# A change to a kernel

A Trainium2 kernel in raw Bass. Each change is traced through the code before it is run; then its result is given, and at the end why.

## The inputs

From the reference program:

~~~python
kernel_name = 'mk_seq_preln_d2_jaxref_r8_9f4d85'
~~~

The reference program's inputs, by name, type and shape:

~~~text
L0_attn_hidden_states: float32 [1, 1024, 256]
L0_attn_Wq: float32 [256, 256]
L0_attn_Wk: float32 [256, 256]
L0_attn_Wv: float32 [256, 256]
L0_attn_Wo: float32 [256, 256]
L0_attn_gamma: float32 [16]
L0_attn_beta: float32 [16]
L0_ffn_router_weight: float32 [16, 256]
L0_ffn_e_bias: float32 [16]
L0_ffn_w_up: float32 [16, 256, 128]
L0_ffn_w_down: float32 [16, 128, 256]
L0_ffn_shared_up: float32 [256, 512]
L0_ffn_shared_down: float32 [512, 256]
L1_attn_wq_down: float32 [256, 192]
L1_attn_wq_nope: float32 [192, 2048]
L1_attn_wq_rope: float32 [192, 1024]
L1_attn_wkv_down: float32 [256, 64]
L1_attn_wv_up: float32 [64, 3072]
L1_attn_wk_nope: float32 [64, 2048]
L1_attn_wk_rope: float32 [64, 1024]
L1_attn_wo: float32 [3072, 256]
L1_ffn_gate_w: float32 [704, 256]
L1_ffn_up_w: float32 [704, 256]
L1_ffn_down_w: float32 [256, 704]
L1_ffn_gate_s: float32 [704]
L1_ffn_up_s: float32 [704]
L1_ffn_down_s: float32 [256]
~~~

## The kernel

This version passes the check below. Parts that the changes do not touch are left out, as marked.

~~~python
import numpy as np
import concourse.bass as bass
from concourse import mybir
from contextlib import ExitStack
F32 = mybir.dt.float32
F32R = mybir.dt.float32r
BF16 = mybir.dt.bfloat16
ALU = mybir.AluOpType
ACT = mybir.ActivationFunctionType
AX = mybir.AxisListType
P = 128
T = 1024
NT = T // P
D = 256
NC = D // P
EPS = 1e-5
H0, D0 = 16, 16
SLOTS = 8
NSH = 4
NR = 16
NE = NSH + NR
# ... lines 22 to 24 left out
DN, DR = 128, 64
QR, KVR = 192, 64
DV = DN + DR
SCALE = 1.0 / float(DN + DR) ** 0.5
# ... lines 29 to 32 left out
def build(nc, x, consts, wqkv, wo0, wr, up, down, wd, wqn, wkn, wqr, wkr, wv, wo1, rope, gu, gsus, dnw, ds, out,
          stop_after=99, dbg=None):
    ctx = ExitStack()
    with ctx:
# ... lines 37 to 41 left out
        X, XN, XTH, XTL = place(0, ("X", [P, NT, D], F32), ("XN", [P, NT, D], F32),
                                ("XTH", [P, NC, T], F32R), ("XTL", [P, NC, T], F32R))
        (IDF, IDB, MASKB, CST, STAT, MV, VE, RSTD, HALF, ROPE, WRR, WRH, WRL, RT, CMB, GSUS, DS) = place(
            32, ("IDF", [P, P], F32), ("IDB", [P, P], BF16), ("MASKB", [P, P], BF16), ("CST", [P, 208], F32),
            ("STAT", [P, NT, 6], F32), ("MV", [P, NT, 2], F32), ("VE", [P, 64], F32), ("RSTD", [P, 64], F32),
            ("HALF", [P, 64], F32), ("ROPE", [P, 2, NT, DR], F32), ("WRR", [P, NC, NR], F32),
            ("WRH", [P, NC, NR], F32R), ("WRL", [P, NC, NR], F32R), ("RT", [P, 8, P], F32),
            ("CMB", [P, NT, NE], F32), ("GSUS", [P, 2, NF], F32), ("DS", [P, D], F32))
        Y, SQ, WC, WS, BETAC, BH, BL, ONE = place(
            48, ("Y", [P, NT, 2, H0, D0], F32), ("SQ", [P, 2, 2 * H0, D0], F32), ("WC", [P, NC, 2 * D], F32),
            ("WS", [P, NC * 2 * H0 + 1], F32), ("BETAC", [1, 2, D0], F32), ("BH", [1, 2 * D], F32R),
# ... lines 53 to 56 left out
        SLT, VA = place(108, ("SLT", [P, 2, NT, H0, SLOTS, D0], BF16), ("VA", [P, NT, H0, D0 + 1], F32))
        VS, SD = place(181, ("VS", [P, NT, 2, H0], F32), ("SD", [P, NT, 2, H0], F32))
        AT, VR = place(181, ("AT", [P, 2, 2304], F32), ("VR", [P, 2, NT, D0 + 1], F32))
        (OT4,) = place(16, ("OT4", [P, H0 // 4, T], F32))
        STK = place(88, ("STK", [P, 2, 2, T], BF16))[0]
        (OT0,) = place(108, ("OT0", [P, NC, T], F32))
        UP, DOWN = place(48, ("UP", [P, NE, NC, MI], F32), ("DOWN", [P, NE, D], F32))
# ... lines 64 to 86 left out
        PS = ctx.enter_context(nc.psum_tensor("PS", [P, 8, 512], F32))
        made = {}
        def sem(name):
            if name not in made:
                made[name] = ctx.enter_context(nc.semaphore(name))
            return made[name]
        loads = {}
        def mm3(o, left, right, start=True, stop=True):
            (lh, ll), (rh, rl) = left, right
            nc.tensor.matmul(o, lh, rh, start=start, stop=False)
            nc.tensor.matmul(o, lh, rl, start=False, stop=False)
            return nc.tensor.matmul(o, ll, rh, start=False, stop=stop)
        def f(ap):
            return ap.bitcast(F32)
# ... lines 101 to 114 stand in the diff
                g = slice(2 * j, 2 * j + 2)
                nc.gpsimd.tensor_scalar(VE[:, g], MV[:, g, 1], 1.0, EPS, ALU.mult, ALU.add).then_inc(sem(f"ln{k}_ve"), 1)
                pool.wait_ge(sem(f"ln{k}_ve"), j + 1)
# ... lines 118 to 127 stand in the diff
            pe.wait_ge(sem(f"ln{k}_xn"), 2 * j + 2)
            if j >= 2:
                pe.wait_ge(sem(f"ln{k}_lo"), j - 1)
            bank = PS[:, banks[j % 2], :].rearrange("p (c t) -> p c t", c=NC)
            for i in range(2):
                for c in range(NC):
                    last = nc.tensor.transpose(bank[:, c, i * P:(i + 1) * P],
                                               XN[:, 2 * j + i, c * P:(c + 1) * P], IDF[:, :])
            last.then_inc(sem(f"ln{k}_tr"), 1)
        def ln_act(act, k, banks):
            for j in range(NT // 2):
# ... lines 139 to 151 stand in the diff
            pool.wait_ge(sem(name), value)
            pool.sem_inc(sem("pool_waited"), 1)
        def tile(tt):
            return slice(tt * P, (tt + 1) * P)
        def qk_bank(tt):
            return PS[:, 2 + tt % 6, :]
        BASE = [0, 1, 3, 6]
        NB = 4
        OPS, SPB = 4, (6, 7)
        LN_BANKS = (0, 1)
        def l0_scores(pe, h, p, g):
            for j in range(g + 1):
                n = BASE[g] + j
                if not (isinstance(h, int) and 10 * h + n < NB):
# ... lines 166 to 171 left out
        def l0_stack(pe, h, qk):
            if not (isinstance(h, int) and 2 * h + qk == 0):
                pe.wait_ge(sem("l0_stke"), 2 * h + qk)
            for tt in range(NT):
                last = nc.tensor.matmul(PS[:, SPB[tt // 4], (tt % 4) * P:(tt % 4 + 1) * P],
                                        SLT[:, qk, tt, bass.ds(h, 1), :, :].rearrange("p o s d -> p (o s d)"),
                                        IDB[:, :], start=True, stop=True)
            last.then_inc(sem("l0_stk"), 1)
        def l0_av(pe, h, p, g):
# ... lines 181 to 183 left out
            if not (isinstance(h, int) and h == 0 and g < 2):
                pe.wait_ge(sem("l0_oev"), 4 * h + g - 1)
            at = AT[:, g % 2, 0:2048].rearrange("p (s t) -> p s t", s=8)
            o = PS[0:D0 + 1, OPS + g % 2, 0:256]
# ... lines 188 to 222 left out
        def dve_stack_out(dve, h, p, qk):
            dve.wait_ge(sem("l0_stk"), 2 * h + qk + 1)
            if not (isinstance(h, int) and h < 2):
# ... lines 226 to 228 left out
        def dve_values(dve, h, p):
            if not (isinstance(h, int) and h < 2):
                dve.wait_ge(sem("l0_av"), 4 * (h - 1))
            nc.vector.tensor_copy(VR[:, p], VA[:, :, bass.ds(h, 1), :].rearrange("p t o e -> p t (o e)"))\
                .then_inc(sem("l0_vr"), 1)
        def dve_out(dve, h, r, g):
            dve.wait_ge(sem("l0_av"), 4 * h + g + 1)
            dst = OT4[32 * r:32 * r + D0 + 1, :, :].rearrange("p q t -> p (q t)")
            nc.vector.tensor_copy(dst[:, bass.ds((h - r) * (T // 4) + 256 * g, 256)], PS[0:D0 + 1, OPS + g % 2, 0:256])\
# ... lines 238 to 250 left out
        def loop_heads4(eng, one):
            one(0, 0, first=True)
            with eng.Fori(0, (H0 - 4) // 4) as i:
# ... lines 254 to 256 left out
            one(H0 - 3, 1)
            one(H0 - 2, 2)
            one(H0 - 1, 3, final=True)
        def loop_heads(eng, one):
            one(0, 0, first=True)
            with eng.Fori(0, H0 // 2 - 1) as i:
                one(2 * i + 1, 1)
                one(2 * i + 2, 0)
            one(H0 - 1, 1, final=True)
        def moe_split(pool, e, p):
            if not (isinstance(e, int) and e < 2):
                pool_wait(pool, "m_up", 2 * e - 2)
            src = UP[:, bass.ds(e, 1), :, :].rearrange("p o c i -> p (o c) i")
            nc.gpsimd.tensor_copy(UPH[:, p], src).then_inc(sem("m_hi"), 1)
            pool_wait(pool, "m_hi", 2 * e + 1)
            nc.gpsimd.tensor_tensor(UPL[:, p], src, f(UPH[:, p]), ALU.subtract).then_inc(sem("m_split"), 1)
            if not (isinstance(e, int) and e < 2):
                pool_wait(pool, "m_dn", 4 * e - 4)
            src = DOWN[:, bass.ds(e, 1), :].rearrange("p o d -> p (o d)")
            nc.gpsimd.tensor_copy(DNH[:, p], src).then_inc(sem("m_hi"), 1)
            pool_wait(pool, "m_hi", 2 * e + 2)
            nc.gpsimd.tensor_tensor(DNL[:, p], src, f(DNH[:, p]), ALU.subtract).then_inc(sem("m_dsplit"), 1)
        def moe_up(pe, e, p):
            pe.wait_ge(sem("m_split"), e + 1)
            for n in range(2):
                if not (isinstance(e, int) and e < 2):
                    pe.wait_ge(sem("m_relu"), 2 * (e - 2) + n + 1)
                for c in range(NC):
                    last = mm3(PS[:, 2 * p + n, :], (UPH[:, p, c, :], UPL[:, p, c, :]),
                               xt(c, slice(512 * n, 512 * n + 512)), start=(c == 0), stop=(c == NC - 1))
                last.then_inc(sem("m_up"), 1)
        def moe_down(pe, e, p):
            for b in range(4):
# ... lines 290 to 293 left out
                if not (isinstance(e, int) and e < 1):
                    pe.wait_ge(sem("m_acc"), 8 * (e - 1) + 2 * b + 2)
                for i in range(2):
                    last = mm3(PS[:, 4 + b, 256 * i:256 * i + 256], (AH[:, p, tile(2 * b + i)], AL[:, p, tile(2 * b + i)]),
                               (DNH[:, p, :], DNL[:, p, :]))
                last.then_inc(sem("m_dn"), 1)
        def moe_act(act, e, p):
            for n in range(2):
                act.wait_ge(sem("m_up"), 2 * e + n + 1)
                if not (isinstance(e, int) and e < 1):
                    act.wait_ge(sem("m_al"), 2 * e - 1 + n)
                nc.scalar.activation(RELU[:, n, :], PS[:, 2 * p + n, :], ACT.Relu).then_inc(sem("m_relu"), 1)
                act.wait_ge(sem("m_relu"), 2 * e + n + 1)
                if not (isinstance(e, int) and e < 2):
                    act.wait_ge(sem("m_dn"), 4 * e - 4)
                nc.scalar.activation(AH[:, p, 512 * n:512 * n + 512], RELU[:, n, :], ACT.Square).then_inc(sem("m_ah"), 1)
                act.wait_ge(sem("m_ah"), 2 * e + n + 1)
                nc.scalar.activation(RELU[:, n, :], RELU[:, n, :], ACT.Square).then_inc(sem("m_sq"), 1)
        def moe_lo(dve, e, p):
            for n in range(2):
# ... lines 314 to 330 stand in the diff
            pe.wait_ge(sem("ld_prod"), 64)
            for half in range(2):
                for m, (r0, r1) in enumerate(((0, P), (P, QR))):
                    bank = 2 * m + half
                    for i in range(8):
                        last = nc.tensor.matmul(PS[0:r1 - r0, bank, 64 * i:64 * i + 64], WQN[:, 8 * half + i, r0:r1],
                                                WKN[:, 8 * half + i, :], start=True, stop=True)
                last.then_inc(sem("p_wn"), 1)
            pe.wait_ge(sem("m_acc"), 8 * NE)
# ... lines 340 to 346 left out
        def l1_products_out(act):
            for half in range(2):
                act.wait_ge(sem("p_wn"), half + 1)
                cols = slice(H1 * DR + 512 * half, H1 * DR + 512 * half + 512)
                nc.scalar.copy(WRN[:, 0, cols], PS[:, half, :]).then_inc(sem("wn"), 1)
                nc.scalar.copy(WRN[0:QR - P, 1, cols], PS[0:QR - P, 2 + half, :]).then_inc(sem("wn"), 1)
# ... lines 353 to 356 left out
        LN2_BANKS = (6, 7)
        def l1_latents(pe):
# ... lines 359 to 361 left out
            for n in range(2):
                pe.wait_ge(sem("ln2_lo"), 2 * n + 2)
                for m in range(2):
                    for c in range(NC):
                        last = mm3(PS[:, 2 * m + n, :], (WDH[:, c, tile(m)], WDL[:, c, tile(m)]),
                                   xt(c, slice(512 * n, 512 * n + 512)), start=(c == 0), stop=(c == NC - 1))
                    last.then_inc(sem("lat"), 1)
            for tt in range(NT):
                for c in range(NC):
                    last = mm3(PS[:, 4, tt * KVR:(tt + 1) * KVR], xt(c, tile(tt)),
# ... lines 372 to 394 left out
        def l1_rotate(dve, tt):
            co = ROPE[:, 0, tt, :].unsqueeze(1).to_broadcast([P, H1, DR])
            h = DR // 2
            for name, banks, buf, ready in (("q_rot", (0, 2), TQ, 3 * tt + 1), ("k_rot", (4, 6), TK, 3 * tt + 3)):
# ... lines 399 to 401 left out
                src = PS[:, banks[0]:banks[1], :].rearrange("p b (h d) -> p (b h) d", d=DR)
                a, b = (buf[:, i, :].rearrange("p (h d) -> p h d", d=DR) for i in range(2))
                nc.vector.tensor_tensor(a, src, co, ALU.mult).then_inc(sem(name), 1)
                for j in range(2):
                    si = ROPE[:, 1, tt, j * h:(j + 1) * h].unsqueeze(1).to_broadcast([P, H1, h])
                    nc.vector.tensor_tensor(b[:, :, j * h:(j + 1) * h], src[:, :, (1 - j) * h:(2 - j) * h], si,
                                            ALU.mult).then_inc(sem(name), 1)
        def l1_sums(pool, tt):
# ... lines 410 to 414 left out
            for e, cols in ((0, slice(0, DR)), (1, slice(2 * P - DR, 2 * P))):
                nc.gpsimd.tensor_tensor(dst[:, :, cols], a[:, :, e], b[:, :, e], ALU.add).then_inc(sem("q_sum"), 1)
# ... lines 417 to 419 left out
            nc.gpsimd.tensor_tensor(KTOK[:, tt % 2, :], TK[:, 0, :], TK[:, 1, :], ALU.add).then_inc(sem("k_sum"), 1)
# ... lines 421 to 426 left out
        def l1_transpose(pe, tt):
            pe.wait_ge(sem("q_sum"), 2 * tt + 2)
            pe.wait_ge(sem("q_un"), tt + 1)
            for g in range(6):
# ... lines 431 to 436 left out
                for i in range(4):
                    col = (4 * (g % 4) + i) * P
                    last = nc.tensor.transpose(PS[:, 6 + g % 2, i * P:(i + 1) * P], src[:, tt % 2, col:col + P], IDF[:, :])
                last.then_inc(sem("q_tr" if g < 4 else "k_tr"), 1)
        def l1_transposed(act, tt):
            for g in range(6):
                act.wait_ge(sem("q_tr" if g < 4 else "k_tr"), 4 * tt + g + 1 if g < 4 else 2 * tt + g - 3)
                dst = (QT if g < 4 else KT)[:, 4 * (g % 4):4 * (g % 4) + 4, tile(tt)]
                nc.scalar.activation(dst, PS[:, 6 + g % 2, :].rearrange("p (h t) -> p h t", h=4), ACT.Copy,
                                     scale=SCALE if g < 4 else 1.0).then_inc(sem("qk_t"), 1)
# ... lines 447 to 455 left out
        def back(h, n, k, total):
            if n - k >= 0:
                return h, n - k
            return None if isinstance(h, int) and h == 0 else (h - 1, n - k + total)
# ... lines 460 to 490 left out
        def a_transpose(pe, h, i):
            pe.wait_ge(sem("a_p"), 8 * h + i + 1)
            tt, w = ORDER[i], p_view(i)
            for b in range(1 + tt // 4):
# ... lines 495 to 497 left out
                for sb in range(4 * b, min(tt + 1, 4 * b + 4)):
                    last = nc.tensor.transpose(PS[:, PT_BANKS + n % 2, tile(sb % 4)], w[:, tile(sb)], IDF[:, :])
# ... lines 500 to 529 left out
        def ring_rows(p):
            return slice(0, DR) if p == 0 else slice(DR, P)
        def key_rows(h, p):
            return KT[ring_rows(p), :, :].rearrange("p q t -> p (q t)")[:, bass.ds((h - p) * (T // 2), T)]
        def a_hi(act, h, p, what):
            if not (isinstance(h, int) and h < 2):
                act.wait_ge(sem("a_s"), 8 * (h - 1))
            if what == 0:
                nc.scalar.copy(QH[:, p, :], QT[:, bass.ds(h, 1), :].rearrange("p o t -> p (o t)"))\
# ... lines 539 to 543 left out
        def a_lo(pool, h, p):
            r = ring_rows(p)
            pool_wait(pool, "a_hi", 2 * h + 1)
            nc.gpsimd.tensor_tensor(QL[:, p, :], QT[:, bass.ds(h, 1), :].rearrange("p o t -> p (o t)"),
                                    f(QH[:, p, :]), ALU.subtract).then_inc(sem("a_lo"), 1)
            pool.wait_ge(sem("a_hi"), 2 * h + 2)
            pool_wait(pool, "a_lo", 2 * h + 1)
            nc.gpsimd.tensor_tensor(KL[r, p, :], key_rows(h, p), f(KH[r, p, :]), ALU.subtract).then_inc(sem("a_lo"), 1)
            pool_wait(pool, "a_lo", 2 * h + 2)
        def a_exp(act, h, i):
# ... lines 554 to 556 left out
            col = bass.ds(8 * h + ORDER[i], 1)
            nc.scalar.activation(p_view(i), s_view(i), ACT.Exp, bias=NM[:, col], accum_out=LS[:, col])\
# ... lines 559 to 566 left out
        def a_max(dve, h, i):
            dve.wait_ge(sem("a_s"), 8 * h + i + 1)
            nc.vector.tensor_reduce(NM[:, bass.ds(8 * h + ORDER[i], 1)], s_view(i), axis=AX.X, op=ALU.max, negate=True)\
                .then_inc(sem("a_m"), 1)
        def a_out(dve, h, i, p):
            dve.wait_ge(sem("a_o"), 8 * h + i + 1)
            c = ORDER[i] * P + p * KVR
            nc.vector.tensor_copy(QT[:, bass.ds(h - p, 1), c:c + KVR].rearrange("p o d -> p (o d)"),
# ... lines 575 to 582 left out
        def a_weights_sum(dve, h):
            dve.wait_ge(sem("a_p"), 8 * h + 8)
            nc.vector.reciprocal(RL[:, bass.ds(8 * h, NT)], LS[:, bass.ds(8 * h, NT)]).then_inc(sem("a_rl"), 1)
        def a_normalise(pool, h, p):
            pool_wait(pool, "a_rl", h + 1)
            pool_wait(pool, "a_n", 8 * h + 8)
            o = QT[:, bass.ds(h - p, 1), :].rearrange("p o (t d) -> p (o t) d", d=P)[:, :, p * KVR:(p + 1) * KVR]
            nc.gpsimd.tensor_tensor(o, o, RL[:, bass.ds(8 * h, NT)].unsqueeze(2).to_broadcast([P, NT, KVR]),
                                    ALU.mult).then_inc(sem("a_on"), 1)
        def o1_banks(tt):
            return (0, 1) if tt % 2 == 0 else (4, 5)
        def o1_transpose(pe, tt):
# ... lines 595 to 597 left out
            for q in range(H1 // 2):
                last = nc.tensor.transpose(PS[:, o1_banks(tt)[q // 4], tile(q % 4)],
                                           QT[:, 2 * q, tile(tt)], IDF[:, :])
                if q % 4 == 3:
                    last.then_inc(sem("o1_tr"), 1)
        def o1_project(pe, tt):
            pe.wait_ge(sem("o1_ta"), tt + 1)
            pe.wait_ge(sem("o1_td"), tt + 1)
            if tt >= 2:
                pe.wait_ge(sem("x3"), tt - 1)
# ... lines 608 to 619 left out
        LN3_BANKS = (6, 7)
        def ff_split(pool, k):
# ... lines 622 to 625 left out
            nc.gpsimd.tensor_tensor(GUL[:, k % 2], GU[:, k], f(GUH[:, k % 2]), ALU.subtract).then_inc(sem("ff_w"), 1)
        def ff_up(pe, k):
# ... lines 628 to 630 left out
            for j in range(2):
                for n in range(2):
                    if k == 0:
                        pe.wait_ge(sem("ln3_lo"), 2 * n + 2)
                    for c in range(NC):
                        last = mm3(PS[:, 4 * (k % 2) + 2 * j + n, :],
                                   (GUH[:, k % 2, NC * j + c, :], GUL[:, k % 2, NC * j + c, :]),
                                   xt(c, slice(512 * n, 512 * n + 512)), start=(c == 0), stop=(c == NC - 1))
# ... lines 639 to 641 left out
            return PS[:, b:b + 2, :].rearrange("p b n -> p (b n)")
        def ff_act(act, k):
            act.wait_ge(sem("ff_gu"), k + 1)
            if k >= 2:
                act.wait_ge(sem("ff_h"), k - 1)
            nc.scalar.activation(EX[:, k % 2, :], gu_banks(k, 0), ACT.Silu, scale=GSUS[:, 0, k:k + 1])\
                .then_inc(sem("ff_ex"), 1)
        def ff_gate(dve, k):
# ... lines 650 to 667 stand in the diff
            hi = RT[:, 4, 0:64].rearrange("p (g a) -> p g a", a=2)
            lo = RT[:, 4, 64:128].rearrange("p (g a) -> p g a", a=2)
            V.tensor_tensor(hi, s4[:, :, :, 0], s4[:, :, :, 1], ALU.max)
            step(V.tensor_tensor(lo, s4[:, :, :, 0], s4[:, :, :, 1], ALU.min))
            t1, t2, t3, gs = (RT[:, 5, 32 * k:32 * k + 32] for k in range(4))
            V.tensor_tensor(t1, hi[:, :, 0], hi[:, :, 1], ALU.max)
            V.tensor_tensor(t2, hi[:, :, 0], hi[:, :, 1], ALU.min)
            step(V.tensor_tensor(t3, lo[:, :, 0], lo[:, :, 1], ALU.max))
            step(V.tensor_tensor(t2, t2, t3, ALU.max))
            step(V.tensor_tensor(gs, t1, t2, ALU.add))
            g3 = gs.rearrange("p (t g) -> p t g", g=NGRP)
            other = g3.unsqueeze(2).to_broadcast([P, NT, NGRP, NGRP])
            own = g3.unsqueeze(3).to_broadcast([P, NT, NGRP, NGRP])
            gt = RT[:, 6, :].rearrange("p (t g o) -> p t g o", t=NT, g=NGRP)
            eq = RT[:, 7, :].rearrange("p (t g o) -> p t g o", t=NT, g=NGRP)
            V.tensor_tensor(gt, other, own, ALU.is_gt)
            step(V.tensor_tensor(eq, other, own, ALU.is_equal))
            tri = LTRI.unsqueeze(1).to_broadcast([P, NT, NR])
            step(V.tensor_tensor(RT[:, 7, :].rearrange("p (t e) -> p t e", t=NT),
                                 RT[:, 7, :].rearrange("p (t e) -> p t e", t=NT), tri, ALU.mult))
            step(V.tensor_tensor(RT[:, 6, :], RT[:, 6, :], RT[:, 7, :], ALU.add))
            step(V.reduce_sum(t1, RT[:, 6, :].rearrange("p (g o) -> p g o", o=NGRP), axis=AX.X))
            step(V.tensor_scalar(t1, t1, 1.5, None, ALU.is_lt))
            step(V.tensor_tensor(RT[:, 3, :].rearrange("p (g o) -> p g o", o=4),
                                 RT[:, 2, :].rearrange("p (g o) -> p g o", o=4),
                                 t1.unsqueeze(2).to_broadcast([P, 32, 4]), ALU.mult))
            key = KEY.unsqueeze(1).to_broadcast([P, NT, NR])
            m = RT[:, 4, 0:NT]
            sel = [r3(6), r3(7)]
            for n in range(2):
                step(V.reduce_max(m, ms, axis=AX.X))
                step(V.tensor_tensor(sel[n], ms, m.unsqueeze(2).to_broadcast([P, NT, NR]), ALU.is_equal))
                step(V.tensor_tensor(sel[n], sel[n], key, ALU.mult))
                step(V.reduce_max(m, sel[n], axis=AX.X))
                step(V.tensor_tensor(sel[n], sel[n], m.unsqueeze(2).to_broadcast([P, NT, NR]), ALU.is_equal))
                if n == 0:
                    step(V.scalar_tensor_tensor(out=ms, in0=sel[0], scalar=NEG, in1=ms, op0=ALU.mult, op1=ALU.add))
            step(V.tensor_tensor(sel[0], sel[0], sel[1], ALU.add))
            step(V.tensor_tensor(sc, sc, sel[0], ALU.mult))
            step(V.reduce_sum(m, sc, axis=AX.X))
            step(V.tensor_scalar(m, m, 1e-20, None, ALU.add))
            step(V.reciprocal(m, m))
            step(V.tensor_tensor(CMB[:, :, NSH:NE], sc, m.unsqueeze(2).to_broadcast([P, NT, NR]), ALU.mult))
        @block.sync
        def _(sp):
            def load(name, dst, src):
                sp.dma_start(dst, src).then_inc(sem("ld_" + name), 16)
            for j in range(2):
                load("x", X[:, 4 * j:4 * j + 4, :], x.rearrange("(t p) d -> p t d", p=P)[:, 4 * j:4 * j + 4, :])
# ... lines 717 to 721 left out
            load("ds", DS[:], ds)
# ... lines 723 to 726 left out
            sp.wait_ge(sem("x1"), NT)
# ... lines 728 to 737 left out
            for tt in range(NT):
                sp.wait_ge(sem("y"), tt + 1)
                sp.dma_start(out[tile(tt), :], XN[:, tt, :]).then_inc(sem("stored"), 16)
            sp.wait_ge(sem("stored"), 16 * NT)
        @block.gpsimd
        def _(pool):
            nc.gpsimd.memset(HALF[:], -0.5).then_inc(sem("half"), 1)
            nc.gpsimd.memset(IDF[:], 0.0).then_inc(sem("cst0"), 1)
            nc.gpsimd.memset(IDB[:], 0.0).then_inc(sem("cst0"), 1)
            nc.gpsimd.memset(MASKB[:], 0.0).then_inc(sem("cst0"), 1)
            nc.gpsimd.memset(VA[:, :, :, D0:D0 + 1], 1.0).then_inc(sem("ones"), 1)
            nc.gpsimd.memset(f(ONE[:]), 1.0).then_inc(sem("one"), 1)
            nc.gpsimd.memset(CMB[:, :, 0:NSH], 1.0).then_inc(sem("ones"), 1)
            pool.wait_ge(sem("cst0"), 3)
            for m in (IDF, IDB):
# ... lines 753 to 759 left out
            for g in range(4):
                pool.wait_ge(sem("l0_p1"), 2 * g + 2)
                for qk in range(2):
                    z = Y[:, 2 * g:2 * g + 2, qk]
                    nc.gpsimd.tensor_tensor(z, z, SLT[:, qk, 2 * g:2 * g + 2, :, 0, :], ALU.subtract)\
# ... lines 765 to 769 left out
            pool.wait_ge(sem("x1"), NT)
            moe_split(pool, 0, 0)
            moe_split(pool, 1, 1)
            with pool.Fori(1, NE // 2) as i:
                moe_split(pool, 2 * i, 0)
                moe_split(pool, 2 * i + 1, 1)
            pool.wait_ge(sem("m_dsplit"), NE)
# ... lines 777 to 795 left out
        def _(act):
# ... lines 797 to 801 left out
            nc.scalar.copy(BH[:], BETAC[:].unsqueeze(1).to_broadcast([1, H0, 2, D0])).then_inc(sem("beta_hi"), 1)
            act.wait_ge(sem("ld_wr"), 16)
            nc.scalar.copy(WRH[:], WRR[:]).then_inc(sem("wr_hi"), 1)
            ln_act(act, 0, LN_BANKS)
            for tt in range(NT):
# ... lines 807 to 809 left out
                nc.scalar.activation(SQ[:, tt % 2], qk_bank(tt).rearrange("p (n d) -> p n d", d=D0), ACT.Square)\
                    .then_inc(sem("l0_csq"), 1)
                nc.scalar.copy(VA[:, tt, :, 0:D0], PS[:, tt % 2, 0:D].rearrange("p (h d) -> p h d", h=H0))\
                    .then_inc(sem("l0_v"), 1)
                if tt % 2:
                    r = slice(tt - 1, tt + 1)
                    act.wait_ge(sem("l0_vs"), tt + 1)
                    nc.scalar.activation(SD[:, r, 0, :], VS[:, r, 0, :], ACT.Sqrt, scale=1.0).then_inc(sem("l0_sd"), 1)
                    nc.scalar.activation(SD[:, r, 1, :], VS[:, r, 1, :], ACT.Sqrt, scale=1.0 / D0)\
# ... lines 819 to 822 left out
                    nc.scalar.copy(SLT[:, qk, 2 * g:2 * g + 2, :, 0, :], Y[:, 2 * g:2 * g + 2, qk]).then_inc(sem("l0_p1"), 1)
            for g in range(4):
                act.wait_ge(sem("l0_r1"), 2 * g + 2)
                for qk, s in ((0, 1), (1, 3)):
                    nc.scalar.copy(SLT[:, qk, 2 * g:2 * g + 2, :, s, :], Y[:, 2 * g:2 * g + 2, qk]).then_inc(sem("l0_p2"), 1)
            loop_heads4(act, lambda h, r, first=False, **kw: act_head(act, h, r % 2, first))
            for j in range(4):
                act.wait_ge(sem("l0_ot"), j + 1)
                bank = PS[:, 6 + j % 2, :].rearrange("p (c t) -> p c t", c=NC)
# ... lines 832 to 838 stand in the diff
                moe_act(act, 2 * i, 0)
                moe_act(act, 2 * i + 1, 1)
            act.wait_ge(sem("ld_wd"), 16)
            nc.scalar.copy(WDH[:], WDR[:]).then_inc(sem("wd_hi"), 1)
            l1_products_out(act)
            ln_act(act, 2, LN2_BANKS)
            for n in range(2):
                act.wait_ge(sem("lat"), 2 * n + 1)
# ... lines 847 to 869 left out
            ln_act(act, 3, LN3_BANKS)
# ... lines 871 to 874 left out
        def _(dve):
            def x_loaded(tt):
# ... lines 877 to 880 left out
            wc = WC[:].rearrange("p c (n d) -> p c n d", d=D0)
            ws = WS[:, 0:NC * 2 * H0].rearrange("p (c n) -> p c n", c=NC)
            nc.vector.tensor_tensor(wc, WQR[:, :, 0:2 * D].rearrange("p c (n d) -> p c n d", d=D0),
                                    GAMMA.unsqueeze(1).unsqueeze(1).to_broadcast([P, NC, 2 * H0, D0]), ALU.mult)\
                .then_inc(sem("wc"), 1)
            nc.vector.reduce_sum(WS[0:1, NC * 2 * H0:NC * 2 * H0 + 1], BETA[0:1, :], axis=AX.X).then_inc(sem("betac"), 1)
            dve.wait_ge(sem("wc"), 1)
            nc.vector.reduce_sum(ws, wc, axis=AX.X).then_inc(sem("wc"), 1)
            dve.wait_ge(sem("betac"), 1)
            for q in range(2):
                nc.vector.scalar_tensor_tensor(
                    out=BETAC[:, q, :], in0=WS[0:1, NC * 2 * H0:NC * 2 * H0 + 1].to_broadcast([1, D0]),
                    scalar=-1.0 / D0, in1=BETA[0:1, :], op0=ALU.mult, op1=ALU.add).then_inc(sem("betac"), 1)
# ... lines 894 to 901 stand in the diff
                .then_inc(sem("wq_lo"), 1)
            dve.wait_ge(sem("beta_hi"), 1)
            nc.vector.tensor_tensor(BL[:].rearrange("p (h q d) -> p h q d", q=2, d=D0),
                                    BETAC[:].unsqueeze(1).to_broadcast([1, H0, 2, D0]),
                                    f(BH[:]).rearrange("p (h q d) -> p h q d", q=2, d=D0), ALU.subtract)\
# ... lines 907 to 913 stand in the diff
                    nc.vector.reduce_sum(VS[:, tt], SQ[:, tt % 2], axis=AX.X).then_inc(sem("l0_vr0"), 1)
                    dve.wait_ge(sem("l0_vr0"), tt + 1)
                    nc.vector.tensor_tensor(VS[:, tt], VS[:, tt], CST[:, 80:112].rearrange("p (q h) -> p q h", q=2),
                                            ALU.add).then_inc(sem("l0_vs"), 1)
                r = slice(2 * j, 2 * j + 2)
                dve.wait_ge(sem("l0_sd"), 2 * j + 2)
                nc.vector.reciprocal(SD[:, r], SD[:, r]).then_inc(sem("l0_rs"), 1)
                dve.wait_ge(sem("l0_rs"), j + 1)
                for tt in (2 * j, 2 * j + 1):
                    nc.vector.tensor_tensor(Y[:, tt].rearrange("p q h d -> p (q h) d"),
                                            qk_bank(tt).rearrange("p (n d) -> p n d", d=D0),
                                            SD[:, tt].rearrange("p q h -> p (q h)").unsqueeze(2)
                                            .to_broadcast([P, 2 * H0, D0]), ALU.mult).then_inc(sem("l0_z"), 1)
            for g in range(4):
                r = slice(2 * g, 2 * g + 2)
                dve.wait_ge(sem("l0_p2"), 2 * g + 2)
                nc.vector.tensor_tensor(SLT[:, 0, r, :, 2, :], Y[:, r, 0], SLT[:, 0, r, :, 1, :], ALU.subtract)\
                    .then_inc(sem("l0_p3"), 1)
                nc.vector.tensor_tensor(SLT[:, 1, r, :, 6, :], Y[:, r, 1], SLT[:, 1, r, :, 3, :], ALU.subtract)\
# ... lines 933 to 936 left out
                nc.vector.tensor_copy(th(k[:, :, :, 1:3]), th(k[:, :, :, 0:1]).to_broadcast([P, 32, 2, D0]))
                nc.vector.tensor_copy(th(k[:, :, :, 4:6]), th(k[:, :, :, 3:4]).to_broadcast([P, 32, 2, D0]))
                nc.vector.tensor_copy(th(q[:, :, :, 6:8]), th(q[:, :, :, 0:2]))
                dve.wait_ge(sem("l0_p3"), 2 * g + 2)
                nc.vector.tensor_copy(th(k[:, :, :, 7:8]), th(k[:, :, :, 6:7]))
                nc.vector.tensor_copy(th(q[:, :, :, 3:6]), th(q[:, :, :, 0:3])).then_inc(sem("l0_slots"), 1)
            dve_stack_out(dve, 0, 0, 0)
            dve_stack_out(dve, 0, 0, 1)
# ... lines 945 to 982 stand in the diff
            dve.wait_ge(sem("ld_rope"), 16)
            for tt in range(NT):
                l1_rotate(dve, tt)
            dve.wait_ge(sem("k_hi"), 1)
            nc.vector.tensor_tensor(KL[P - KVR:P, 0, :], LT[P - KVR:P, 1, :], f(KH[P - KVR:P, 0, :]), ALU.subtract)\
                .then_inc(sem("k_lo"), 1)
            dve.wait_ge(sem("k_hi"), 2)
            nc.vector.tensor_tensor(KL[0:KVR, 1, :], PB[0:KVR, 0, :], f(KH[0:KVR, 1, :]), ALU.subtract)\
                .then_inc(sem("k_lo"), 1)
            def one(h, p, first=False, final=False):
                for i in range(NT):
                    dve_unit(dve, h, p, i)
                    if i == 2 and not first:
                        a_weights_sum(dve, h - 1)
            loop_heads(dve, one)
            for i in range(NT - 3, NT):
                a_group_out(dve, H1 - 1, i, 0)
                a_out(dve, H1 - 1, i - 1, 1)
# ... lines 1001 to 1014 stand in the diff
            for tt in range(NT):
                dve.wait_ge(sem("ff_y"), tt + 1)
                nc.vector.tensor_tensor(XN[:, tt], PS[:, tt, 0:D], DS[:], ALU.mult).then_inc(sem("y_ds"), 1)
                dve.wait_ge(sem("y_ds"), tt + 1)
                nc.vector.tensor_tensor(XN[:, tt], XN[:, tt], X[:, tt], ALU.add).then_inc(sem("y"), 1)
        @block.tensor
        def _(pe):
            pe.wait_ge(sem("ident"), 3)
            for j in range(4):
                ln_pe(pe, 0, LN_BANKS, j)
# ... lines 1025 to 1027 left out
            for tt in range(NT):
# ... lines 1029 to 1033 left out
                for c in range(NC):
                    mm3(qk_bank(tt), xt(c, tile(tt)), (WQH[:, c, 0:2 * D], WQL[:, c, 0:2 * D]), start=(c == 0),
# ... lines 1036 to 1039 left out
                for c in range(NC):
                    last = mm3(PS[:, tt % 2, 0:D], xt(c, tile(tt)), (WQH[:, c, 2 * D:], WQL[:, c, 2 * D:]),
# ... lines 1042 to 1050 left out
            l0_av(pe, H0 - 1, 1, 3)
            pe.wait_ge(sem("l0_oev"), 4 * H0)
            for tt in range(NT):
                if tt >= 4:
                    pe.wait_ge(sem("l0_on"), tt - 3)
                for q in range(H0 // 4):
                    last = nc.tensor.transpose(PS[:, tt % 4, q * P:(q + 1) * P], OT4[:, q, tile(tt)], IDF[:, :])
                last.then_inc(sem("l0_tok"), 1)
            for j in range(4):
                pe.wait_ge(sem("l0_on"), 2 * j + 2)
                if j >= 2:
                    pe.wait_ge(sem("l0_oT"), j - 1)
                bank = PS[:, 6 + j % 2, :].rearrange("p (c t) -> p c t", c=NC)
                for i in range(2):
                    for c in range(NC):
                        last = nc.tensor.transpose(bank[:, c, i * P:(i + 1) * P],
                                                   XN[:, 2 * j + i, c * P:(c + 1) * P], IDF[:, :])
                last.then_inc(sem("l0_ot"), 1)
            pe.wait_ge(sem("ld_wo0"), 16)
            for tt in range(NT):
                pe.wait_ge(sem("l0_oT"), tt // 2 + 1)
                if tt >= 2:
                    pe.wait_ge(sem("x1"), tt - 1)
                for c in range(NC):
# ... lines 1075 to 1098 stand in the diff
                if j == 0:
                    pe.wait_ge(sem("w2"), 4)
                ln_pe(pe, 2, LN2_BANKS, j)
            l1_latents(pe)
            pe.wait_ge(sem("ld_wrn"), 32)
            pe.wait_ge(sem("wn0"), 1)
            for tt in range(NT):
                l1_project(pe, tt)
                if tt:
# ... lines 1108 to 1113 left out
                    pe_unit(pe, h, p, i)
            loop_heads(pe, one)
            for i in range(NT - 3, NT):
                a_transpose(pe, H1 - 1, i)
                a_values(pe, H1 - 1, i - 1)
            a_values(pe, H1 - 1, NT - 1)
            pe.wait_ge(sem("a_on"), H1)
            o1_transpose(pe, 0)
            for tt in range(NT):
# ... lines 1123 to 1130 stand in the diff
            pe.wait_ge(sem("ld_dnw"), 16)
            for tt in range(NT):
                for k in range(NF):
                    last = nc.tensor.matmul(PS[:, tt, 0:D], HT[:, k, tile(tt)], DNW[:, k, :],
                                            start=(k == 0), stop=(k == NF - 1))
                last.then_inc(sem("ff_y"), 1)
def rope_tables():
    inv = 1.0 / (np.float32(10000.0) ** (np.arange(0, DR, 2, dtype=np.float32) / np.float32(DR)))
# ... lines 1139 to 1142 left out
def layout(i):
# ... lines 1144 to 1150 left out
    cst[:, 80:96], cst[:, 96:112] = EPS * D0, EPS * D0
# ... lines 1152 to 1156 left out
    up = np.concatenate([i["L0_ffn_shared_up"].reshape(D, NSH, MI).transpose(1, 0, 2), i["L0_ffn_w_up"]], 0)
    a["up"] = up.reshape(NE, NC, P, MI).transpose(2, 0, 1, 3)
    down = np.concatenate([i["L0_ffn_shared_down"].reshape(NSH, MI, D), i["L0_ffn_w_down"]], 0)
# ... lines 1160 to 1187 left out
    a["ds"] = np.broadcast_to(i["L1_ffn_down_s"], (P, D))
# ... lines 1189 to 1202 left out
~~~

## The check

Each version is built for the chip and then run in the instruction-level simulator with its race detector on. The run must end, and the outputs must be finite and agree with the reference within bounds. A version can fail by a data race, a semaphore race, a deadlock, NaN or inf, wrong values, a read of memory that it has not written, or a refusal by the build. The simulator fills memory that was never written with NaN and refuses most reads of bytes that still belong to an earlier tile.

## Change 1, to the kernel above

~~~diff
--- before.py
+++ after.py
@@ -101,14 +101,13 @@
         GAMMA, BETA = CST[:, 0:16], CST[:, 16:32]
         EBIAS, KEY, LTRI = CST[:, 32:48], CST[:, 48:64], CST[:, 64:80]
         block = ctx.enter_context(nc.Block())
-        def ln_dve_stats(dve, k, x_ready):
-            for tt in range(NT):
+        def ln_dve_stats(dve, k, x_ready, j):
+            for tt in (2 * j, 2 * j + 1):
                 x_ready(tt)
                 nc.vector.bn_stats(STAT[:, tt, :], X[:, tt, :]).then_inc(sem(f"ln{k}_stat"), 1)
-                if tt % 2:
-                    for t2 in (tt - 1, tt):
-                        dve.wait_ge(sem(f"ln{k}_stat"), t2 + 1)
-                        nc.vector.bn_aggr(MV[:, t2, :], STAT[:, t2, :]).then_inc(sem(f"ln{k}_var"), 1)
+            for tt in (2 * j, 2 * j + 1):
+                dve.wait_ge(sem(f"ln{k}_stat"), tt + 1)
+                nc.vector.bn_aggr(MV[:, tt, :], STAT[:, tt, :]).then_inc(sem(f"ln{k}_var"), 1)
         def ln_pool(pool, k):
             for j in range(NT // 2):
                 pool.wait_ge(sem(f"ln{k}_var"), 2 * j + 2)
@@ -118,10 +117,9 @@
                 if k == 0 and j == 0:
                     pool.wait_ge(sem("half"), 1)
                 nc.gpsimd.tensor_tensor(RSTD[:, g], VE[:, g], HALF[:, g], ALU.pow).then_inc(sem(f"ln{k}_rstd"), 1)
-        def ln_dve_norm(dve, k):
-            for tt in range(NT):
-                if tt % 2 == 0:
-                    dve.wait_ge(sem(f"ln{k}_rstd"), tt // 2 + 1)
+        def ln_dve_norm(dve, k, j):
+            dve.wait_ge(sem(f"ln{k}_rstd"), j + 1)
+            for tt in (2 * j, 2 * j + 1):
                 nc.vector.tensor_scalar(XN[:, tt, :], X[:, tt, :], MV[:, tt, 0:1], RSTD[:, tt:tt + 1],
                                         ALU.subtract, ALU.mult).then_inc(sem(f"ln{k}_xn"), 1)
         def ln_pe(pe, k, banks, j):
@@ -139,13 +137,20 @@
                 act.wait_ge(sem(f"ln{k}_tr"), j + 1)
                 bank = PS[:, banks[j % 2], :].rearrange("p (c t) -> p c t", c=NC)
                 nc.scalar.copy(XTH[:, :, 256 * j:256 * j + 256], bank).then_inc(sem(f"ln{k}_hi"), 1)
-        def ln_dve_lo(dve, k, banks):
-            for j in range(NT // 2):
-                dve.wait_ge(sem(f"ln{k}_hi"), j + 1)
-                bank = PS[:, banks[j % 2], :].rearrange("p (c t) -> p c t", c=NC)
-                cols = slice(256 * j, 256 * j + 256)
-                nc.vector.tensor_tensor(XTL[:, :, cols], bank, f(XTH[:, :, cols]), ALU.subtract)\
-                    .then_inc(sem(f"ln{k}_lo"), 1)
+        def ln_dve_lo(dve, k, banks, j):
+            dve.wait_ge(sem(f"ln{k}_hi"), j + 1)
+            bank = PS[:, banks[j % 2], :].rearrange("p (c t) -> p c t", c=NC)
+            cols = slice(256 * j, 256 * j + 256)
+            nc.vector.tensor_tensor(XTL[:, :, cols], bank, f(XTH[:, :, cols]), ALU.subtract)\
+                .then_inc(sem(f"ln{k}_lo"), 1)
+        def ln_dve(dve, k, banks, x_ready):
+            for j in range(NT // 2 + 2):
+                if j < NT // 2:
+                    ln_dve_stats(dve, k, x_ready, j)
+                if 1 <= j <= NT // 2:
+                    ln_dve_norm(dve, k, j - 1)
+                if j >= 2:
+                    ln_dve_lo(dve, k, banks, j - 2)
         def xt(c, cols):
             return XTH[:, c, cols], XTL[:, c, cols]
         def pool_wait(pool, name, value):
@@ -314,17 +319,19 @@
                 dve.wait_ge(sem("m_sq"), 2 * e + n + 1)
                 nc.vector.tensor_tensor(AL[:, p, 512 * n:512 * n + 512], RELU[:, n, :],
                                         f(AH[:, p, 512 * n:512 * n + 512]), ALU.subtract).then_inc(sem("m_al"), 1)
+        def moe_acc_bank(dve, e, b):
+            dve.wait_ge(sem("m_dn"), 4 * e + b + 1)
+            for i in range(2):
+                tt = 2 * b + i
+                if not (isinstance(e, int) and e < 1):
+                    dve.wait_ge(sem("m_acc"), 8 * (e - 1) + tt + 1)
+                nc.vector.scalar_tensor_tensor(
+                    out=X[:, tt, :], in0=PS[:, 4 + b, 256 * i:256 * i + 256],
+                    scalar=CMB[:, tt, bass.ds(e, 1)], in1=X[:, tt, :], op0=ALU.mult, op1=ALU.add)\
+                    .then_inc(sem("m_acc"), 1)
         def moe_acc(dve, e):
             for b in range(4):
-                dve.wait_ge(sem("m_dn"), 4 * e + b + 1)
-                for i in range(2):
-                    tt = 2 * b + i
-                    if not (isinstance(e, int) and e < 1):
-                        dve.wait_ge(sem("m_acc"), 8 * (e - 1) + tt + 1)
-                    nc.vector.scalar_tensor_tensor(
-                        out=X[:, tt, :], in0=PS[:, 4 + b, 256 * i:256 * i + 256],
-                        scalar=CMB[:, tt, bass.ds(e, 1)], in1=X[:, tt, :], op0=ALU.mult, op1=ALU.add)\
-                        .then_inc(sem("m_acc"), 1)
+                moe_acc_bank(dve, e, b)
         def grab(bank, n, rows=slice(0, P)):
             return PS[rows, bank, 0:n]
         def l1_products(pe):
@@ -650,18 +657,20 @@
             dve.wait_ge(sem("ff_ex"), k + 1)
             nc.vector.scalar_tensor_tensor(out=HT[:, k, :], in0=gu_banks(k, 1), scalar=GSUS[:, 1, k:k + 1],
                                            in1=EX[:, k % 2, :], op0=ALU.mult, op1=ALU.mult).then_inc(sem("ff_h"), 1)
-        def router(dve):
+        def router(dve, between):
             count = [0]
             def step(ins):
                 count[0] += 1
                 ins.then_inc(sem("rt"), 1)
+                if count[0] in between:
+                    between[count[0]]()
                 dve.wait_ge(sem("rt"), count[0])
             def r3(i):
                 return RT[:, i, :].rearrange("p (t e) -> p t e", t=NT)
-            ex, sc, s, ms = r3(0), r3(1), r3(2), r3(3)
+            sc, s, ms = r3(1), r3(2), r3(3)
             V = nc.vector
-            dve.wait_ge(sem("rt_exp"), 1)
-            step(V.tensor_scalar(sc, ex, 1.0, None, ALU.add))
+            dve.wait_ge(sem("rt_tok"), 1)
+            step(V.tensor_scalar(RT[:, 1, :], PS[:, 6, 0:P], 1.0, None, ALU.add))
             step(V.reciprocal(sc, sc))
             step(V.tensor_tensor(s, sc, EBIAS.unsqueeze(1).to_broadcast([P, NT, NR]), ALU.add))
             s4 = RT[:, 2, :].rearrange("p (g a b) -> p g a b", a=2, b=2)
@@ -832,7 +841,8 @@
                 nc.scalar.copy(OT0[:, :, 256 * j:256 * j + 256], bank).then_inc(sem("l0_oT"), 1)
             ln_act(act, 1, LN_BANKS)
             act.wait_ge(sem("logits"), 1)
-            nc.scalar.activation(RT[:, 0, :], PS[:, 4, 0:P], ACT.Exp, scale=-1.0).then_inc(sem("rt_exp"), 1)
+            nc.scalar.activation(RT[0:NR].rearrange("p a b -> p (a b)"), PS[0:NR, 4:6, :].rearrange("p b n -> p (b n)"),
+                                 ACT.Exp, scale=-1.0).then_inc(sem("rt_exp"), 1)
             moe_act(act, 0, 0)
             moe_act(act, 1, 1)
             with act.Fori(1, NE // 2) as i:
@@ -894,8 +904,10 @@
             dve.wait_ge(sem("wc"), 2)
             nc.vector.scalar_tensor_tensor(out=wc, in0=ws.unsqueeze(3).to_broadcast([P, NC, 2 * H0, D0]),
                                            scalar=-1.0 / D0, in1=wc, op0=ALU.mult, op1=ALU.add).then_inc(sem("wc"), 1)
-            ln_dve_stats(dve, 0, x_loaded)
-            ln_dve_norm(dve, 0)
+            for j in range(NT // 2):
+                ln_dve_stats(dve, 0, x_loaded, j)
+            for j in range(NT // 2):
+                ln_dve_norm(dve, 0, j)
             dve.wait_ge(sem("wq_hi"), 2)
             nc.vector.tensor_tensor(WQL[:, :, 0:2 * D], WC[:], f(WQH[:, :, 0:2 * D]), ALU.subtract).then_inc(sem("wq_lo"), 1)
             nc.vector.tensor_tensor(WQL[:, :, 2 * D:], WQR[:, :, 2 * D:], f(WQH[:, :, 2 * D:]), ALU.subtract)\
@@ -907,7 +919,8 @@
                 .then_inc(sem("beta_lo"), 1)
             dve.wait_ge(sem("wr_hi"), 1)
             nc.vector.tensor_tensor(WRL[:], WRR[:], f(WRH[:]), ALU.subtract).then_inc(sem("wr_lo"), 1)
-            ln_dve_lo(dve, 0, LN_BANKS)
+            for j in range(NT // 2):
+                ln_dve_lo(dve, 0, LN_BANKS, j)
             for j in range(4):
                 for tt in (2 * j, 2 * j + 1):
                     dve.wait_ge(sem("l0_csq"), tt + 1)
@@ -945,38 +958,50 @@
             dve_values(dve, 0, 0)
             loop_heads4(dve, lambda h, r, **kw: dve_head(dve, h, r, **kw))
             dve_out(dve, H0 - 1, 3, 3)
-            for tt in range(NT):
-                dve.wait_ge(sem("l0_tok"), tt + 1)
-                o = PS[:, tt % 4, :].rearrange("p (h e) -> p h e", h=H0)
-                z = RT[:, tt, 0:H0]
-                nc.vector.tensor_scalar(z, o[:, :, D0], EPS, None, ALU.add).then_inc(sem("l0_z1"), 1)
-                dve.wait_ge(sem("l0_z1"), tt + 1)
+            for b in range(2):
+                dve.wait_ge(sem("l0_tok"), 4 * b + 4)
+                o = PS[:, 0:4, :].rearrange("p b (h e) -> p b h e", h=H0)
+                z = RT[:, 4 * b:4 * b + 4, 0:H0]
+                nc.vector.tensor_scalar(z, o[:, :, :, D0], EPS, None, ALU.add).then_inc(sem("l0_z1"), 1)
+                dve.wait_ge(sem("l0_z1"), b + 1)
                 nc.vector.reciprocal(z, z).then_inc(sem("l0_z2"), 1)
-                dve.wait_ge(sem("l0_z2"), tt + 1)
-                nc.vector.tensor_tensor(XN[:, tt].rearrange("p (h d) -> p h d", h=H0), o[:, :, 0:D0],
-                                        z.unsqueeze(2).to_broadcast([P, H0, D0]), ALU.mult).then_inc(sem("l0_on"), 1)
-            for tt in range(NT):
+                dve.wait_ge(sem("l0_z2"), b + 1)
+                for i in range(4):
+                    nc.vector.tensor_tensor(XN[:, 4 * b + i].rearrange("p (h d) -> p h d", h=H0), o[:, i, :, 0:D0],
+                                            z[:, i].unsqueeze(2).to_broadcast([P, H0, D0]), ALU.mult)\
+                        .then_inc(sem("l0_on"), 1)
+            def x1(tt):
                 dve.wait_ge(sem("l0_wo"), tt + 1)
                 nc.vector.tensor_tensor(X[:, tt], PS[:, 4 + tt % 2, 0:D], X[:, tt], ALU.add).then_inc(sem("x1"), 1)
-            ln_dve_stats(dve, 1, lambda tt: dve.wait_ge(sem("x1"), tt + 1))
-            ln_dve_norm(dve, 1)
-            ln_dve_lo(dve, 1, LN_BANKS)
-            moe_lo(dve, 0, 0)
-            moe_lo(dve, 1, 1)
-            router(dve)
+                dve.wait_ge(sem("x1"), tt + 1)
+            ln_dve(dve, 1, LN_BANKS, x1)
+            between = {1: lambda: moe_lo(dve, 0, 0), 5: lambda: moe_lo(dve, 1, 1), 13: lambda: moe_lo(dve, 2, 0),
+                       21: lambda: moe_lo(dve, 3, 1)}
+            for e in range(NSH - 1):
+                for b in range(4):
+                    between[8 * e + 8 + b] = lambda e=e, b=b: moe_acc_bank(dve, e, b)
+            router(dve, between)
             dve.wait_ge(sem("ones"), 2)
-            moe_acc(dve, 0)
-            with dve.Fori(1, NE // 2) as i:
+            def experts(i):
                 moe_lo(dve, 2 * i, 0)
                 moe_acc(dve, 2 * i - 1)
                 moe_lo(dve, 2 * i + 1, 1)
                 moe_acc(dve, 2 * i)
-            moe_acc(dve, NE - 1)
-            ln_dve_stats(dve, 2, lambda tt: dve.wait_ge(sem("m_acc"), 8 * NE - NT + tt + 1))
-            ln_dve_norm(dve, 2)
+            experts(NSH // 2)
+            with dve.Fori(NSH // 2 + 1, NE // 2) as i:
+                experts(i)
             dve.wait_ge(sem("wd_hi"), 1)
             nc.vector.tensor_tensor(WDL[:], WDR[:], f(WDH[:]), ALU.subtract).then_inc(sem("wd_lo"), 1)
-            ln_dve_lo(dve, 2, LN2_BANKS)
+            def x2(tt):
+                if tt % 2 == 0:
+                    moe_acc_bank(dve, NE - 1, tt // 2)
+                dve.wait_ge(sem("m_acc"), 8 * NE - NT + tt + 1)
+            for j in range(NT // 2):
+                ln_dve_stats(dve, 2, x2, j)
+            for j in range(NT // 2):
+                ln_dve_norm(dve, 2, j)
+            for j in range(NT // 2):
+                ln_dve_lo(dve, 2, LN2_BANKS, j)
             for n in range(2):
                 dve.wait_ge(sem("lat"), 2 * n + 2)
                 nc.vector.tensor_copy(LT[:, 1, 512 * n:512 * n + 512], PS[:, 2 + n, :]).then_inc(sem("lt"), 1)
@@ -1001,14 +1026,13 @@
             a_out(dve, H1 - 1, NT - 1, 1)
             a_weights_sum(dve, H1 - 1)
             o1_out(dve, 0, 1)
-            for tt in range(NT):
+            def x3(tt):
                 if tt + 1 < NT:
                     o1_out(dve, tt + 1, 1)
                 dve.wait_ge(sem("o1"), tt + 1)
                 nc.vector.tensor_tensor(X[:, tt], PS[:, 2 + tt % 2, 0:D], X[:, tt], ALU.add).then_inc(sem("x3"), 1)
-            ln_dve_stats(dve, 3, lambda tt: dve.wait_ge(sem("x3"), tt + 1))
-            ln_dve_norm(dve, 3)
-            ln_dve_lo(dve, 3, LN3_BANKS)
+                dve.wait_ge(sem("x3"), tt + 1)
+            ln_dve(dve, 3, LN3_BANKS, x3)
             dve.wait_ge(sem("ld_ds"), 16)
             for k in range(NF):
                 ff_gate(dve, k)
@@ -1075,24 +1099,35 @@
                     last = nc.tensor.matmul(PS[:, 4 + tt % 2, 0:D], OT0[:, c, tile(tt)], WO0[:, c, :],
                                             start=(c == 0), stop=(c == NC - 1))
                 last.then_inc(sem("l0_wo"), 1)
-            for j in range(4):
-                ln_pe(pe, 1, LN_BANKS, j)
+                if tt in (5, 7):
+                    ln_pe(pe, 1, LN_BANKS, (tt - 5) // 2)
+            ln_pe(pe, 1, LN_BANKS, 2)
+            ln_pe(pe, 1, LN_BANKS, 3)
             pe.wait_ge(sem("wr_lo"), 1)
-            for tt in range(NT):
-                pe.wait_ge(sem("ln1_lo"), tt // 2 + 1)
+            pe.wait_ge(sem("x1"), NT)
+            for n in range(2):
+                pe.wait_ge(sem("ln1_lo"), 2 * n + 2)
                 for c in range(NC):
-                    last = mm3(PS[:, 4, tt * NR:(tt + 1) * NR], xt(c, tile(tt)), (WRH[:, c, :], WRL[:, c, :]),
+                    last = mm3(PS[0:NR, 4 + n, :], (WRH[:, c, :], WRL[:, c, :]), xt(c, slice(512 * n, 512 * n + 512)),
                                start=(c == 0), stop=(c == NC - 1))
             last.then_inc(sem("logits"), 1)
             moe_up(pe, 0, 0)
+            pe.wait_ge(sem("rt_exp"), 1)
+            for tt in range(NT):
+                last = nc.tensor.transpose(PS[:, 6, tt * NR:(tt + 1) * NR], RT[0:NR, tt, :], IDF[0:NR, 0:NR])
+            last.then_inc(sem("rt_tok"), 1)
             moe_up(pe, 1, 1)
-            pe.wait_ge(sem("rt_exp"), 1)
+            pe.wait_ge(sem("rt"), 1)
             moe_down(pe, 0, 0)
-            with pe.Fori(1, NE // 2) as i:
+            def experts(i):
                 moe_up(pe, 2 * i, 0)
                 moe_down(pe, 2 * i - 1, 1)
                 moe_up(pe, 2 * i + 1, 1)
                 moe_down(pe, 2 * i, 0)
+            experts(1)
+            experts(NSH // 2)
+            with pe.Fori(NSH // 2 + 1, NE // 2) as i:
+                experts(i)
             moe_down(pe, NE - 1, 1)
             l1_products(pe)
             for j in range(4):
@@ -1123,8 +1158,10 @@
                 if tt + 1 < NT:
                     o1_transpose(pe, tt + 1)
                 o1_project(pe, tt)
-            for j in range(4):
-                ln_pe(pe, 3, LN3_BANKS, j)
+                if tt in (5, 7):
+                    ln_pe(pe, 3, LN3_BANKS, (tt - 5) // 2)
+            ln_pe(pe, 3, LN3_BANKS, 2)
+            ln_pe(pe, 3, LN3_BANKS, 3)
             for k in range(NF):
                 ff_up(pe, k)
             pe.wait_ge(sem("ff_h"), NF)
~~~

### Trace

1. The hunks in order:
 - LN helpers: `ln_dve_stats`, `ln_dve_norm` and `ln_dve_lo` take a pair index j. New `ln_dve` staggers them (STAT, MV, XN, XTL; `ln{k}_*`).
 - `moe_acc_bank` is split out (X, banks 4 to 7, `m_dn`, `m_acc`).
 - `router(dve, between)` puts callbacks before self-waits. Its first op reads bank 6 and waits `rt_tok`.
 - ACT: Exp reads `PS[0:NR, 4:6]` and writes `RT[0:NR]`.
 - DVE: ln0 and ln2 become loops; l0 normalisation goes in batches of four banks; x1, x2, x3 are folded into stats; WDL moves earlier; experts are peeled.
 - PE: `ln_pe(1)` and `ln_pe(3)` are interleaved after tt 5 and 7. Logits are transposed into banks 4 and 5, then returned to token order in bank 6; there are new waits on `x1`, `rt_exp` and `rt`; the expert loop is peeled.

2. l0 normalisation. Can `l0_tok` and `l0_on` lock? PE issues tt 0 to 3 freely; DVE waits `4 * b + 4` = 4. The z operands are [P,4,16] on both sides, since 512 = 16 x 32. The multiply for i=0 raises `l0_on` to 1 and PE tt=4 (`tt - 3` = 1) overwrites bank 0, while DVE reads banks 1 to 3. tt=7 needs 4, available. b=1 waits 8, uses RT rows 4 to 7, and ends with `l0_on` = 8. Each bank is rewritten only after its multiply, and the z op over all four banks finished before any multiply. Closed by `pe.wait_ge(sem("l0_on"), tt - 3)`.

3. ln1 interleave, DVE side:
 - j=0: x1(0), x1(1), stats 0.
 - j=1: x1(2), x1(3), norm 0, `ln1_xn` = 2.
 - j=2: x1(4), x1(5) need `l0_wo` 6, then norm 1 and lo 0, which waits `ln1_hi` 1.
 PE after tt=5 has issued six projections and runs `ln_pe(1, ..., 0)`, needing xn 2. ACT makes hi 1, having finished `l0_oT`. lo 0 completes. PE tt=6 needs x1 5 and tt=7 needs 6, both done. DVE j=3 needs `l0_wo` 8, then norm 2 and lo 1; `ln_pe` 1 needs xn 4, done at j=2. `ln_pe` 2 needs xn 6 and lo 1; `ln_pe` 3 needs xn 8 (j=4) and lo 2 (j=4). No cycle.

4. Memory under early ln1. XTH and XTL occupy KiB 16 to 32, shared with OT4. OT4's last reads are the `l0_tok` transposes, which precede all wo matmuls on PE; the Trainium skill says matmuls complete in program order. XN's l0 readers are also earlier PE transposes. Banks 0 and 1 were drained through `l0_on` 8. The wo loop uses banks 4 and 5. Nothing overlaps there.

5. Logits. `PS[0:NR, 4 + n, :]` is [16,512], K=128, one bank each. Are banks 4 and 5 still being read by x1? `pe.wait_ge(sem("x1"), NT)` closes it. `start=(c == 0)` opens one group per bank, so no second group clears bits there. Exp reads 1024 written columns and writes `RT[0:16]` as 8 x 128, so `RT[e, tt, t]` holds expert e of token 128tt+t. The transposes turn [16,128] into [128,16] at tt*16 with a 16x16 identity, both fp32. That is the (t e) layout r3 expects. RT's old z values were last read before `l0_on` 8.

6. Bank 6: earlier ACT reads ended with `l0_oT` 4, waited on in the wo loop. DVE reads it after `rt_tok`, and `moe_down(0)` follows `pe.wait_ge(sem("rt"), 1)`. Banks 4 and 5 are freed by `rt_exp`. The DVE write to RT row 1 follows `rt_tok`, hence all PE reads of RT. PE's up 0 (banks 0 and 1) follows `ln1_lo` 4. All `rt` increments come from DVE in order.

7. Router steps: 1 add, 2 reciprocal, 3 bias, 4 lo, 5 t3, 6 t2, 7 gs, 8 eq, 9 tri, 10 add, 11 sum, 12 lt, 13 mask, 14 to 19 for n=0, 20 to 24 for n=1, 25 to 30 the tail. Total 30. Callback keys 1, 5, 13, 21, 8-11, 16-19, 24-27 are distinct and all reached.

8. Do callbacks deadlock?
 - 1: lo(0) needs `m_sq` 2; up 0 stands before the token transposes. ACT runs Exp, then act 0.
 - 5: lo(1) needs `m_sq` 4; up 1 comes after the transposes, and ACT needs `m_al` 2, met.
 - 8-11: acc(0) needs `m_dn` 4; down 0 needs `rt` 1 and lo(0).
 - 13: lo(2) needs up 2, `m_al` 4, `m_dn` 4. Pool split 2 needs `m_up` 2 and `m_dn` 4.
 - 16-19: acc(1) after down 1, needing `m_acc` 8.
 - 21: lo(3) needs `m_al` 6 and `m_dn` 8.
 - 24-27: acc(2) needs `m_dn` 12; down 2 needs `m_acc` 16.
 All are met earlier. `AL[:, p]` reuse is covered because `m_sq` of e follows ACT's wait on `m_dn` 4e-4.

9. CMB. `moe_acc_bank` reads `CMB[:, tt, 0]` before `dve.wait_ge(sem("ones"), 2)`. Who wrote it, and is the write ordered? The Pool memset of `CMB[:, :, 0:NSH]` stands before Pool's layer-norm work, whose `ln0_rstd` and `ln1_rstd` increments DVE has waited on. An instruction completes when all eight cores are done, and each Q7 is strict FIFO per the Trainium skill, so a later Pool increment implies the memset landed. Columns 4 to 19 are written only at step 30, with `moe_acc(3)` still on column 3. Ordered, though indirectly.

10. Peeled loops. DVE: lo 4, acc 3, lo 5, acc 4; Fori 3 to 9 starts with lo 6, acc 5; middle i=6 gives lo 12, acc 11, lo 13, acc 12; last i=9 gives lo 18, acc 17, lo 19, acc 18. acc 19 sits in x2. PE gives up 2, down 1, up 3, down 2, then i=2, then the same range, then down 19. Nothing doubled or missing.

11. Tail. DVE waits `wd_hi` before acc 19. ACT needs `m_al` 38 (lo 18) and `m_dn` 72 (acc 17 already required it), so it passes. Whether the load behind `ld_wd` waits for the last `m_acc`, and where WDL lies, is in lines left out. PE's `m_acc` 160 wait is met inside stats, before norm; x2's bank order matches down 19.

12. ln3. j=2 on DVE evacuates tiles 5 and 6, reaches x3 6, then waits `ln3_hi` 1. ACT must first finish its o1 tiles, tile 7 included. PE after tt=5 does `ln_pe` 0 (xn 2 ready), then transpose 7 into banks 4 and 5, whose tile 5 is drained; its own waits are left out. Project 6 needs `o1_td` 7 (tiles 0 to 6, done) and x3 5. Then hi 1, lo 0, j=3 drains tile 7. Banks 6 and 7 are separate from 0 to 5. Overlays of XN and XTH with o1 buffers, and Pool's place for `ln_pool(3)`, are left out.

13. The riskiest new accesses in print are the early CMB read, closed by in-order Pool completion and the `rstd` waits, and bank 6, closed by `rt` 1. No printed line yields a cycle or overlap. The residual risk is hidden overlays and load waits around WD and ln3. The forecast is a pass.

Verdict before the run: it passes the check (chance of passing: 77 in 100).

### Result

The version passed the check.

## Why change 1 passed

A near version deadlocked:

~~~text
DeadlockException: Deadlock detected!
simulate(): machine quiescent with 61 timeline(s) still parked — deadlock:
  core 0 I-1182: parked on SemWait { wait: SyncWait { sync_type: semaphore, id: 193, ant_name: Some("p_w2"), wait_mode: sem_ge_imm, wait_value: Some(1), wait_reg: None }, receive_overhead_ns: 8 }
  core 0 I-2768: parked on SemWait { wait: SyncWait { sync_type: semaphore, id: 196, ant_name: Some("ln2_hi"), wait_mode: sem_ge_imm, wait_value: Some(1), wait_reg: None }, receive_overhead_ns: 7 }
[cut]
~~~

From that version to this one:

~~~diff
--- before.py
+++ after.py
@@ -997,5 +997,10 @@
                     moe_acc_bank(dve, NE - 1, tt // 2)
                 dve.wait_ge(sem("m_acc"), 8 * NE - NT + tt + 1)
-            ln_dve(dve, 2, LN2_BANKS, x2)
+            for j in range(NT // 2):
+                ln_dve_stats(dve, 2, x2, j)
+            for j in range(NT // 2):
+                ln_dve_norm(dve, 2, j)
+            for j in range(NT // 2):
+                ln_dve_lo(dve, 2, LN2_BANKS, j)
             for n in range(2):
                 dve.wait_ge(sem("lat"), 2 * n + 2)
@@ -1154,6 +1159,8 @@
                     o1_transpose(pe, tt + 1)
                 o1_project(pe, tt)
-            for j in range(4):
-                ln_pe(pe, 3, LN3_BANKS, j)
+                if tt in (5, 7):
+                    ln_pe(pe, 3, LN3_BANKS, (tt - 5) // 2)
+            ln_pe(pe, 3, LN3_BANKS, 2)
+            ln_pe(pe, 3, LN3_BANKS, 3)
             for k in range(NF):
                 ff_up(pe, k)
~~~

The easiest break is the last expert's accumulation, now folded into `x2`. PE waits `pe.wait_ge(sem("m_acc"), 8 * NE)`, which is 160, inside `l1_products`, before any `ln_pe(pe, 2, LN2_BANKS, j)`. `ln2_hi` follows those transposes. DVE must therefore finish all four banks of expert 19 before it waits for `ln2_hi`. The full loop of `ln_dve_stats(dve, 2, x2, j)` before the norm and lo loops does this: `m_acc` goes from 152 to 160.

The near version called `ln_dve(dve, 2, LN2_BANKS, x2)`. At j=2 it had accumulated banks 0 to 2, so `m_acc` was 158. It then ran `ln_dve_lo` for pair 0, waiting `ln2_hi` 1, while bank 3 came only at j=3. PE needed 160 and stood before its transposes. I-2768, parked on `ln2_hi` 1, is likely that DVE wait. I-1182, parked on `p_w2` 1, is likely a consumer of products behind the PE wait; those lines are left out.

The same stagger holds for layers 1 and 3 because `ln_pe` for pair 0 is issued after tt=5, before PE asks for the last tiles. The deciding rule comes from the code, in-order issue with blocking waits, and the message fits it.

The trace in hindsight. The forecast was right. Step 11 decided it: "PE's `m_acc` 160 wait is met inside stats, before norm". Step 13 ranked the CMB read and bank 6 as riskiest and did not carry that ordering forward.

Step 1 is false in "there are new waits on `x1`, `rt_exp` and `rt`": `pe.wait_ge(sem("rt_exp"), 1)` was already there and moved ahead of the token transposes; only the other two are new. Step 3 is false in "lo 2 (j=4)": `ln_pe` for pair 3 waits `ln1_lo` at `j - 1` = 2, and that count is reached by `ln_dve_lo` of pair 1 at j=3, not at j=4. The conclusion that there is no cycle stands.

The 30 router steps, peeled expert ranges and values 38, 72 and 160 recount correctly. Steps 11 and 12 left WD placement, the `ld_wd` load and the o1 overlays open on left-out lines. The pass settles these for the simulator only; behaviour on a chip is not run. Step 9's Pool order rests on each Q7 core's strict FIFO order and on a later instruction completing only when all eight cores are done, as the Trainium skill describes them; DVE's own wait on the memset's `ones` increment stands after the first read.

To carry over. When accumulation is folded into a staggered stats/norm/lo pipeline, compare the semaphore count reached before the first lo wait with what the transposing engine demands before its first transpose. Here it is 158 against 160 if staggered, and 160 if all stats run first.
